# A change to a kernel

A Trainium2 kernel in raw Bass. Each change is traced through the code before it is run; then its result is given, and at the end why.

## The inputs

The reference program's inputs, by name, type and shape:

~~~text
L0_attn_a_x: float32 [1, 2048, 128]
L0_attn_a_Wq: float32 [128, 128]
L0_attn_a_Wk: float32 [128, 128]
L0_attn_a_Wv: float32 [128, 128]
L0_attn_b_Wq: float32 [128, 128]
L0_attn_b_bq: float32 [128]
L0_attn_b_Wk: float32 [128, 128]
L0_attn_b_bk: float32 [128]
L0_attn_b_Wv: float32 [128, 128]
L0_attn_b_bv: float32 [128]
L0_attn_b_Wp: float32 [128, 128]
L0_attn_b_bp: float32 [128]
L0_ffn_Wr: float32 [128, 8]
L0_ffn_br: float32 [8]
L0_ffn_W1: float32 [8, 128, 512]
L0_ffn_b1: float32 [8, 512]
L0_ffn_W2: float32 [8, 512, 128]
L0_ffn_b2: float32 [8, 128]
L1_attn_a_in_proj_w: float32 [512, 128]
L1_attn_a_conv_w: float32 [256, 1, 4]
L1_attn_a_conv_b: float32 [256]
L1_attn_a_x_proj_w: float32 [64, 256]
L1_attn_a_dt_proj_w: float32 [256, 64]
L1_attn_a_dt_proj_b: float32 [256]
L1_attn_a_A_log: float32 [256]
L1_attn_a_D: float32 [256]
L1_attn_a_out_proj_w: float32 [128, 256]
L1_attn_b_W_DQ: float32 [128, 32]
L1_attn_b_b_DQ: float32 [32]
L1_attn_b_W_UQ: float32 [32, 1024]
L1_attn_b_b_UQ: float32 [1024]
L1_attn_b_W_DKV: float32 [128, 32]
L1_attn_b_b_DKV: float32 [32]
L1_attn_b_W_UK: float32 [32, 1024]
L1_attn_b_b_UK: float32 [1024]
L1_attn_b_W_UV: float32 [32, 1024]
L1_attn_b_b_UV: float32 [1024]
L1_attn_b_W_QR: float32 [32, 256]
L1_attn_b_b_QR: float32 [256]
L1_attn_b_W_KR: float32 [128, 32]
L1_attn_b_b_KR: float32 [32]
L1_attn_b_W_O: float32 [1024, 128]
L1_attn_b_b_O: float32 [128]
L1_ffn_kernel: float32 [128, 128]
L1_ffn_bias: float32 [128]
L1_ffn_a: float32 [128, 16]
L1_ffn_b: float32 [16, 128]
L2_attn_a_W_in: float32 [128, 512]
L2_attn_a_conv_w: float32 [256, 1, 3]
L2_attn_a_conv_b: float32 [256]
L2_attn_a_W_B: float32 [256, 16]
L2_attn_a_W_C: float32 [256, 16]
L2_attn_a_A: float32 [16]
L2_attn_a_D: float32 [256]
L2_attn_a_W_out: float32 [256, 128]
L2_attn_b_wq: float32 [16, 128, 8]
L2_attn_b_bq: float32 [16, 1, 8]
L2_attn_b_wk: float32 [16, 128, 8]
L2_attn_b_bk: float32 [16, 1, 8]
L2_attn_b_wv: float32 [16, 128, 8]
L2_attn_b_bv: float32 [16, 1, 8]
L2_attn_b_wo: float32 [128, 128]
L2_attn_b_bo: float32 [128]
L2_ffn_wi: float32 [512, 128]
L2_ffn_bi: float32 [512]
L2_ffn_wo: float32 [128, 512]
L2_ffn_bo: float32 [128]
L2_ffn_lora_A: float32 [8, 16, 128]
L2_ffn_lora_B: float32 [8, 512, 16]
L2_ffn_gate_w: float32 [8, 128]
L2_ffn_gate_b: float32 [8]
L3_attn_a_Wq: float32 [128, 128]
L3_attn_a_Wk: float32 [128, 128]
L3_attn_a_Wv: float32 [128, 128]
L3_attn_a_Wkl: float32 [128, 128]
L3_attn_a_Wvl: float32 [128, 128]
L3_attn_a_haar_Wk: float32 [4, 8, 8]
L3_attn_a_haar_Wv: float32 [4, 8, 8]
L3_attn_a_haar_scale: float32 [4]
L3_attn_a_Wg: float32 [128, 256]
L3_attn_a_bg: float32 [128]
L3_attn_a_Wgo: float32 [1, 128]
L3_attn_a_bgo: float32 [1]
L3_attn_a_Wo: float32 [128, 128]
L3_attn_a_bo: float32 [128]
L3_attn_b_w_qkv: float32 [128, 384]
L3_attn_b_w_out: float32 [128, 128]
L3_attn_b_b_out: float32 [128]
L3_attn_b_mask_logits: float32 [5]
L3_ffn_gate_w: float32 [128, 8]
L3_ffn_gate_b: float32 [8]
L3_ffn_w1: float32 [8, 128, 512]
L3_ffn_b1: float32 [8, 512]
L3_ffn_w2: float32 [8, 512, 128]
L3_ffn_b2: float32 [8, 128]
~~~

## The kernel

This version passes the check below. Parts that the changes do not touch are left out, as marked.

~~~python
from contextlib import ExitStack
import numpy as np
import concourse.bass as bass
from concourse import mybir
F32 = mybir.dt.float32
BF16 = mybir.dt.bfloat16
ACT = mybir.ActivationFunctionType
ALU = mybir.AluOpType
AX = mybir.AxisListType
P = 128
T = 2048
D = 128
NT = T // P
CW = 512
NC = T // CW
TPC = CW // P
# ... lines 17 to 39 left out
    def sb(self, name, shape, dt=F32):
        return self.stack.enter_context(self.nc.sbuf_tensor(f"{self.name}_{name}", shape, dt))
# ... lines 42 to 47 left out
    def __init__(self, rows, rest, jobs, Vt, Wv, bv=None, turned=None, task=None):
        self.rows, self.rest, self.jobs, self.turned, self.Vt, self.Wv, self.bv, self.task = rows, rest, jobs, turned, Vt, Wv, bv, task
def residual_and_norm(g, pairs=None, bias=None, routed=False, first=False, jobs=(), jobs_ready=None, tables_in=None, heads=None, router=None, tokens=None):
# ... lines 51 to 53 left out
    with Stage(g, "norm") as st:
# ... lines 55 to 61 left out
        XB = 2 if tokens is None else NC
# ... lines 63 to 108 left out
        def first_part(act, n):
            if heads.turned is not None:
                act.wait_ge(turned, n + 1)
                act.activation(part(0, n), of(heads.rest, n), ACT.Identity).then_inc(first_done, 1)
# ... lines 113 to 116 left out
        def less_first(dve, n):
            dve.wait_ge(first_done, n + 1)
            rest = of(heads.rest, n)
            if heads.turned is not None:
                dve.tensor_tensor(rest, rest, part(0, n), ALU.subtract).then_inc(first_less, 1)
# ... lines 122 to 128 left out
        def second_part(act, n):
            act.wait_ge(on_dve if heads.turned is None else first_less, n + 1)
            act.activation(part(1, n), of(heads.rest, n), ACT.Identity).then_inc(second_done, 1)
        def less_second(dve, n):
            dve.wait_ge(second_done, n + 1)
            rest = of(heads.rest, n)
            dve.tensor_tensor(rest, rest, part(1, n), ALU.subtract).then_inc(second_less, 1)
# ... lines 136 to 139 left out
        with nc.Block() as block:
# ... lines 141 to 300 left out
            def _(pool):
# ... lines 302 to 312 left out
                def turn(n):
                    pool.wait_ge(on_dve, 2 * n + 2)
                    pool.tensor_tensor(of(heads.rest, n), of(heads.rest, n), of(heads.turned, n), ALU.add).then_inc(turned, 1)
                def third_part(n):
                    pool.wait_ge(second_less, n + 1)
                    pool.tensor_copy(part(2, n), of(heads.rest, n)).then_inc(third_done, 1)
# ... lines 319 to 495 left out
E_N = 8
# ... lines 497 to 499 left out
def split3(ch, dve, parts, value, rest):
    ch.link(dve.tensor_copy(parts[0], value))
    ch.link(dve.tensor_tensor(rest, value, parts[0], ALU.subtract))
    ch.link(dve.tensor_copy(parts[1], rest))
    ch.link(dve.tensor_tensor(rest, rest, parts[1], ALU.subtract))
    ch.link(dve.tensor_copy(parts[2], rest))
# ... lines 506 to 526 left out
    rows = 19
# ... lines 528 to 577 left out
    at = result_rows(n)
# ... lines 579 to 584 left out
def routed_experts(g, probability, name, b2):
    nc, W, v, X = g.nc, g.W, g.logits, g.X
    tokens, results = g.scratch["tokens"], g.scratch["results"]
    S, PICKS = SLOT_TILES, 2 * NT
    QUARTERS, PARTS = 4, 3
    PQ = PICKS // QUARTERS
    WB, XB, YB, AHEAD = 3, 10, 12, 8
# ... lines 592 to 595 left out
    with Stage(g, "routed") as st:
# ... lines 597 to 608 left out
        both = st.sb("both", [P, E_N, NT], BF16)
        upto, first = st.sb("upto", [P, E_N, NT]), st.sb("first", [P, E_N, NT])
# ... lines 611 to 616 left out
        place = st.sb("place", [P, 2, PICKS])
# ... lines 618 to 653 left out
        with nc.Block() as block:
# ... lines 655 to 804 left out
            def _(dve):
# ... lines 806 to 827 left out
                dve.tensor_tensor(in_tile[:], W["slot_tiles"].unsqueeze(1).to_broadcast([P, PICKS, S]),
                                  place[:, 0, :].unsqueeze(2).to_broadcast([P, PICKS, S]), ALU.is_equal).then_inc(in_tile_ready, 1)
                for q in range(QUARTERS):
# ... lines 831 to 834 left out
                    dve.tensor_tensor(lane[:, n, :], W["lanes"].unsqueeze(1).to_broadcast([P, PQ, P]),
                                      place[:, 1, n].unsqueeze(2).to_broadcast([P, PQ, P]), ALU.is_equal).then_inc(lane_ready, 1)
# ... lines 837 to 869 left out
                if not probability:
                    dve.wait_ge(gates_made, 2)
                    dve.tensor_reduce(gates[:], gate_table[:, 0:PARTS * S].rearrange("p (a s) -> p s a", s=S), AX.X, ALU.add).then_inc(gates_ready, 1)
# ... lines 873 to 902 left out
SETS = 3
ROW = DH + 1
SCALE = 1.0 / float(np.sqrt(DH))
def exp_steps(causal):
    if causal:
        which = [[(j, c, c) for c in range(NC)] for j in range(4)]
        which += [[(4 + i, 1, 1), (4 + i, 2, 2), (4 + i, 3, 3), (12 + i, 3, 4)] for i in range(4)]
        which += [[(8 + i, 2, 2), (8 + i, 3, 3), (9 + i, 2, 5), (9 + i, 3, 4)] for i in (0, 2)]
    else:
        which = [[(j, c, c) for c in range(NC)] for j in range(NT)]
# ... lines 913 to 915 left out
        for j, c, place in tiles:
# ... lines 917 to 922 left out
def max_units(causal):
# ... lines 924 to 926 left out
    whole = [(8 + n, 0, 1024, False) for n in range(8)]
    pairs = [(whole[4 + n], diagonal[(0, 8, 1, 9)[n]]) for n in range(4)]
    pairs += [(diagonal[low + at], diagonal[9 - low + at]) for low in (2, 3, 4) for at in (0, 8)]
    units = []
    while len(units) < 24:
        if len(units) in SINGLES:
# ... lines 933 to 939 left out
class HeadRows:
# ... lines 941 to 950 left out
        self.FILLED = 16 * sets
# ... lines 952 to 963 left out
    def copy_keys(self, eng, a):
        for i, b in enumerate(self.places[1]):
            if a == b:
                eng.dma_start(self.ks[0][DH * i:DH * (i + 1), :], self.k[a][0:DH, :]).then_inc(self.rows_in[0], 16)
# ... lines 968 to 985 left out
    n, at = 3 - a, (0, 3, 5)[a] * DH
# ... lines 987 to 989 left out
    n, at = 3 - a, (0, 3, 5)[a] * DH
# ... lines 991 to 994 left out
    rows = slice(h * DH, (h + 1) * DH)
# ... lines 996 to 1003 left out
def head_loop(g, Vt, attnT, rows, causal):
    nc = g.nc
    groups, S = exp_steps(causal)
# ... lines 1007 to 1009 left out
    units = max_units(causal)
    U = len(units)
    SB, PS = 3, 12
    AHEAD = 7 if causal else 8
# ... lines 1014 to 1025 left out
    with Stage(g, "heads") as st:
# ... lines 1027 to 1038 left out
        m, mrest = st.sb("m", [P, NT]), st.sb("mrest", [P, NT])
        mparts = st.sb("mparts", [P, 3, NT], BF16)
        mT = [st.sb(f"mT{i}", [3 * NT, P], BF16) for i in range(2)]
        m_in = [st.sem(f"m_in{i}") for i in range(SETS)]
# ... lines 1043 to 1062 left out
        with nc.Block() as block:
# ... lines 1064 to 1077 left out
            def _(sp):
# ... lines 1079 to 1090 left out
                def put_maxima(sp, h):
                    sp.wait_ge(ex_done, turned(h) + 1)
                    sp.dma_start(qs[h % SETS][TWICE:SUM_ROWS, :], mT[h % 2][:]).then_inc(m_in[h % SETS], 16)
# ... lines 1094 to 1099 left out
                sp.wait_ge(rows.filled, rows.FILLED)
# ... lines 1101 to 1123 left out
            def _(pe):
                def max_pass(xs):
# ... lines 1126 to 1140 left out
                    for x in xs:
                        _i, _half, w, diag = units[x % U]
                        if diag:
                            pe.matmul(mps[x % 2][:, w - P:w], g.ident_bf[:], g.mask_q[:], start=False, stop=True).then_inc(mx_ready, 1)
                def turn_max(h):
# ... lines 1146 to 1149 left out
                    pe.transpose(sps[e % SB][:, 0:P // 2].bitcast(BF16)[0:3 * NT, :], mparts[:].rearrange("p a t -> p (a t)"),
                                 g.ident_bf[:]).then_inc(sc_ready, 1)
                def scores(h, n, j, c, off, _place):
                    e = entry(h, n)
                    if n == 0:
                        pe.wait_ge(m_in[h % SETS], m_there(h))
# ... lines 1156 to 1161 left out
                    for low in range(0, P if diag else 0, QUAD):
                        ins = pe.matmul(sps[e % SB][low:low + QUAD, 0:P], g.ident_bf[:, low:low + QUAD], g.mask_k[:], start=False, stop=True,
                                        tile_position=(0, low))
                    ins.then_inc(sc_ready, 1)
                def product(h, s):
# ... lines 1167 to 1174 left out
                    for n, j, c, off, place in groups[s]:
                        row = 32 * (c if place < NC else place - NC)
                        p = pslot[(h * S + n) % PS][:, 0:CW - off]
                        if causal and (s == 0 or place >= NC):
# ... lines 1179 to 1186 left out
                while x < U + FIRST // 2:
# ... lines 1188 to 1190 left out
                while x < U + FIRST:
# ... lines 1192 to 1194 left out
                for h in range(HEADS):
                    for s, group in enumerate(groups):
                        for tile_of in group:
                            n = tile_of[0]
                            scores(h, *tile_of)
                            while x < due(h, n):
                                both = causal and x % U not in SINGLES
# ... lines 1202 to 1207 left out
                        late.append((h * S + group[-1][0], (h, s)))
                for _n, which in late:
                    product(*which)
                pe.wait_ge(inverted, 1)
                pe.wait_ge(spread_in, 16)
                pe.wait_ge(mx_taken, HEADS * U)
# ... lines 1214 to 1217 left out
            def _(act):
                def copy_max(h):
                    e = turned(h)
                    act.wait_ge(sc_ready, e + 1)
                    if h >= 2:
                        act.wait_ge(m_in[(h - 2) % SETS], m_there(h - 2))
                    act.activation(mT[h % 2][:], sps[e % SB][:, 0:P // 2].bitcast(BF16)[0:3 * NT, :], ACT.Identity).then_inc(ex_done, 1)
# ... lines 1225 to 1236 left out
                act.dma_start(qs[0][TWICE:SUM_ROWS, :], mT[0][:]).then_inc(m_in[0], 16)
# ... lines 1238 to 1253 left out
            def _(dve):
                def join_max(h):
                    dve.wait_ge(mx_taken, U * (h + 1))
# ... lines 1257 to 1265 left out
                for x in range(HEADS * U):
                    h, u = divmod(x, U)
                    i, half, w, _d = units[u]
# ... lines 1269 to 1294 left out
        rows = HeadRows(mem.enter_context(Stage(g, "head_rows")), SETS, TWICE, g.minus[0:3, :], True)
# ... lines 1296 to 1301 left out
        head_loop(g, Vt, attnT, rows, causal=False)
# ... lines 1303 to 1307 left out
        rows = HeadRows(mem.enter_context(Stage(g, "head_rows")), SETS, TWICE, g.minus[0:3, :], True)
# ... lines 1309 to 1326 left out
        head_loop(g, Vt, attnT, rows, causal=True)
# ... lines 1328 to 1333 left out
        rows = HeadRows(mem.enter_context(Stage(g, "head_rows")), SETS, TWICE, g.minus[0:3, :], True)
# ... lines 1335 to 1373 left out
        head_loop(g, Vt, attnT, rows, causal=False)
# ... lines 1375 to 1400 left out
        both = st.sb("both", [P, 2, DI])
# ... lines 1402 to 1729 left out
def lora_experts(g):
    nc, nT, yT, W, ready = g.nc, g.nT, g.yT, g.W, g.loaded["L2f"]
    BANKS, UNITS = 4, NC * NF
    with ExitStack() as stages:
# ... lines 1734 to 1737 left out
        st = stages.enter_context(Stage(g, "lora"))
# ... lines 1739 to 1748 left out
        with nc.Block() as block:
            @block.tensor
            def _(pe):
# ... lines 1752 to 1767 left out
                def first(u):
# ... lines 1769 to 1789 left out
                for u in range(UNITS):
# ... lines 1791 to 1794 left out
                    first(u)
# ... lines 1796 to 1807 left out
            def _(act):
# ... lines 1809 to 1811 left out
                def relu(u, which, there, done):
# ... lines 1813 to 1816 left out
                    act.activation(hr[which][u % 2][:], hps[u % BANKS][:], ACT.Relu, bias=W["L2f_bi"][:, f:f + 1]).then_inc(done, 1)
# ... lines 1818 to 1826 left out
            def _(dve):
                out = Chain(dve, o_ready)
                def masked(c, which):
                    dve.wait_ge(e_ready, 2 * c + which + 1)
                    dve.tensor_tensor(am[which][:, chunk(c)], aT[:, chunk(c)], eps[:], ALU.mult).then_inc(am_ready, 1)
# ... lines 1832 to 1851 left out
MLA_H, DC, DK = 8, 32, 128
MLA_SCALE = 1.0 / float(np.sqrt(DK + DC))
KC = 2 * DC
TRIPLE = 3 * DC
def latent_attention(g):
    nc, W, ready, nT = g.nc, g.W, g.loaded["L1b"], g.nT
    with Stage(g, "mla_mem") as mem:
        keys = mem.sb("keys", [P, T])
# ... lines 1860 to 1865 left out
        with Stage(g, "mla_loop_mem") as lm:
# ... lines 1867 to 1870 left out
            q_side = [lm.sb(f"q_side{i}", [P, CW], BF16) for i in range(2)]
            minus = lm.sb("minus", [P, P], BF16)
            residual_and_norm(g, *g.pending, jobs=[Job(keys, [(W["L1b_Wk2"], nT)], W["L1b_bk2"]),
                                                   Job(cq, [(W["L1b_Wq"], nT)], W["L1b_bq"])], jobs_ready=ready)
            with Stage(g, "mla_prep") as st:
                vps = st.ps("vps", [P, NT, DC])
                gps = st.ps("gps", [P, MLA_H, DC + 1])
# ... lines 1878 to 1883 left out
                def copies(rows, source):
                    return [(maps[rows, :, :].rearrange("p h (r a) -> p h r a", r=4), source[:, :, 0:DC].unsqueeze(2).to_broadcast([DC, MLA_H, 4, DC])),
                            (tilt[rows, :], source[:, :, DC])]
                with nc.Block() as block:
                    @block.tensor
                    def _(pe):
                        uq, uk, uv, wo = (W[f"L1b_{n}"].rearrange("p (h j) -> p h j", h=MLA_H) for n in ("UQ1T", "UKT", "UVT", "WO"))
                        for h in range(MLA_H):
                            for low in (0, KC):
                                ins = pe.matmul(gps[low:low + DC, h, :], uk[:, h, :], uq[:, h, :], start=True, stop=True, tile_position=(0, low))
                        ins.then_inc(g_ready, 1)
                        for i in range(NT):
                            ins = pe.matmul(vps[:, i, :], nT[:, tile(i)], W["L1b_Wk"][:, 0:DC], start=True, stop=True)
# ... lines 1897 to 1905 left out
                    def _(pool):
                        pool.memset(minus[:], -1.0).then_inc(cleared, 1)
                        for t in q_side:
                            pool.memset(t[:], 0.0).then_inc(cleared, 1)
                        pool.wait_ge(cleared, 3)
                        for c in range(NC):
                            r = slice(DC * c, DC * (c + 1))
                            pool.tensor_copy(queries[r, :], cq[r, chunk(c)]).then_inc(copied, 1)
                    @block.vector
                    def _(dve):
# ... lines 1916 to 1919 left out
                        dve.memset(Vt[:, :, DC:2 * DC], 1.0)
                        dve.memset(rough_q[TRIPLE:TRIPLE + 3, :], 1.0)
                        dve.wait_ge(g_ready, 1)
                        for low in (0, KC):
                            for out, value in copies(slice(low, low + DC), gps[low:low + DC, :, :]):
# ... lines 1925 to 1930 left out
                        dve.tensor_tensor(Vt[:, :, 0:DC], vps[:], W["L1b_bkv"].unsqueeze(1).to_broadcast([P, NT, DC]), ALU.add)
# ... lines 1932 to 1938 left out
                    def _(act):
                        for low in (DC, KC + DC):
                            for out, value in copies(slice(low, low + DC), rope[low:low + DC]):
# ... lines 1942 to 1951 left out
            latent_head_loop(g, kh, queries, rough_q, q_side, minus, keys, maps, tilt, Vt, pc)
        residual_and_norm(g, [(pc[0], Bm[:, 0, :]), (pc[1], Bm[:, 1, :])], ybias[:])
def latent_head_loop(g, kh, queries, rough_q, q_side, minus, keys, maps, tilt, Vt, pc):
    nc = g.nc
    S = NT * 2
    U = NT * 2
    RING = 3
    SLOTS = 10
# ... lines 1960 to 1965 stand in the diff
    DIRECT = 12
    ADDS = DIRECT - 1
    PARTS = 3 * NT
    LASTH = MLA_H - 1
    K_ROWS = TRIPLE + 3
    with Stage(g, "latent_heads") as st:
        ring = [st.ps(f"ring{i}", [P, 2 * CW]) for i in range(RING)]
        ops = st.ps("ops", [P, CW])
        misc = st.ps("misc", [P, CW])
        tps = misc[:, 0:P // 2].bitcast(BF16)
        tilt_rows = misc[:].bitcast(BF16)
        rough_k = [st.sb(f"rough_k{i}", [P, T], BF16) for i in range(2)]
        tiltT = st.sb("tiltT", [PARTS, MLA_H, P], BF16)
# ... lines 1979 to 1981 left out
        STAGED = 2 * (MLA_H - KEPT)
# ... lines 1983 to 1987 left out
        kh_in = [st.sem(f"kh_in{i}") for i in range(2)]
        tilt_rest = pslot[0][:, 0:P].rearrange("p (h t) -> p h t", h=MLA_H)
        tilt_parts = pslot[1][:].bitcast(BF16)[:, 0:MLA_H * PARTS].rearrange("p (h a t) -> p h a t", h=MLA_H, a=3)
# ... lines 1991 to 1997 stand in the diff
        (k_ready, k_copied, k_rounded, k_rest, sc_ready, ex_done, pv_done, z_done, mx_ready, mx_taken, m_split,
         m_turned, m_copied, o_copied, o_out, dve_done, dve_cleared) = (st.sem(n) for n in (
             "k_ready", "k_copied", "k_rounded", "k_rest", "sc_ready", "ex_done", "pv_done", "z_done",
             "mx_ready", "mx_taken", "m_split", "m_turned", "m_copied", "o_copied", "o_out", "dve_done", "dve_cleared"))
        tilt_ready, tilt_split_done, tilt_split, tilt_turned, tilt_scaled, tilt_copied = (st.sem(n) for n in (
            "tilt_ready", "tilt_split_done", "tilt_split", "tilt_turned", "tilt_scaled", "tilt_copied"))
# ... lines 2004 to 2006 left out
        def rows_of(h):
            return pc[h // 4][DC * (h % 4):DC * (h % 4 + 1), :]
        def slot(p, h):
            return pslot[(S * h + p) % SLOTS]
        def sums_done(h):
            return (added_last, 0) if h == LASTH else (added, ADDS * h)
        def taken(eng, p, h):
            if p // 2 < DIRECT:
# ... lines 2015 to 2035 stand in the diff
            return ring[home[place[which]]]
        def bank(which, x):
            return pair_of(which)[:, x * CW:(x + 1) * CW]
        freed = {place["score", h, p]: (ex_done, S * h + p + 1) for h in range(MLA_H) for p in range(S)}
        freed.update({place["max", h, u]: (mx_taken, U * h + u + 1) for h in range(MLA_H) for u in range(U)})
        freed.update({place["keys", h, x]: (k_rest, 2 * h + x + 1) for h in range(KEPT) for x in range(2)})
# ... lines 2042 to 2049 stand in the diff
            done, base = sums_done(h)
            eng.wait_ge(ex_done, S * h + 2 * j + x + 1)
            if j > 1:
                eng.wait_ge(done[x], base + j - 1)
            so_far = slot(x, h)[:] if j == 1 else psum[h % 2][:, x, :]
            eng.tensor_tensor(psum[h % 2][:, x, :], so_far, slot(2 * j + x, h)[:], ALU.add).then_inc(done[x], 1)
        with nc.Block() as block:
            @block.sync
            def _(sp):
                def store(sp, h):
                    sp.wait_ge(o_divided, h + 1)
                    for c in range(NC if h + 1 < MLA_H else 2):
# ... lines 2062 to 2074 stand in the diff
                    h, at = KEPT + i // 2, half_of(i % 2)
                    sp.wait_ge(staged_made, 2 * i + 2)
                    sp.dma_start(g.scratch["latent_keys"][h][:, at], staged[i % 4][0:DC, :]).then_inc(staged_out[i % 4], 16)
                    sp.wait_ge(staged_rest, i + 1)
                    sp.dma_start(g.scratch["latent_rough"][h][:, at], staged_rough[i % 4][0:TRIPLE, :]).then_inc(staged_rough_out[i % 4], 16)
# ... lines 2080 to 2088 stand in the diff
                        for i in range(4):
                            sp.wait_ge(staged_rough_out[i], 16 * STAGED // 4)
                    if h + 2 < MLA_H:
                        sp.wait_ge(sc_ready, 2 * S * h + 1)
# ... lines 2093 to 2102 left out
            def _(pool):
                for i in range(STAGED):
                    low = staged_rough[i % 4][DC:KC, :]
                    pool.wait_ge(staged_made, 2 * i + 2)
                    pool.tensor_tensor(low, staged[i % 4][DC:KC, :], low, ALU.subtract).then_inc(staged_rest, 1)
                for i in range(4):
                    pool.wait_ge(staged_rough_out[i], 16 * STAGED // 4)
                for h in range(LASTH):
# ... lines 2111 to 2116 left out
            def _(pe):
                def make_keys(h, pair):
                    wait_for_banks(pe, ("keys", h, pair))
                    for x in range(2):
                        half = slice(KC * x, KC * (x + 1))
                        pe.matmul(bank(("keys", h, pair), x), maps[half, h, :], keys[half, chunk(2 * pair + x)], start=True, stop=True).then_inc(k_ready, 1)
                def max_pair(h, u):
                    i, pair = u % NT, u // NT
                    if i == 0:
                        if h < KEPT:
                            pe.wait_ge(k_rest, 2 * h + pair + 1)
# ... lines 2128 to 2130 left out
                    for x in range(2):
                        ins = pe.matmul(bank(("max", h, u), x), rough_q[0:K_ROWS, tile(i)], rough_k[h % 2][0:K_ROWS, chunk(2 * pair + x)],
                                        start=True, stop=True)
                    ins.then_inc(mx_ready, 1)
                def turn_max(h):
# ... lines 2136 to 2145 stand in the diff
                            pe.wait_ge(kh_in[h % 2], 16 * NC * (h // 2))
                    wait_for_banks(pe, ("score", h, p))
                    for x in range(2):
                        c = 2 * (p % 2) + x
                        r = slice(DC * c, DC * (c + 1))
                        pe.matmul(bank(("score", h, p), x), kh[h % 2][r, tile(p // 2)], queries[r, :], start=True, stop=False,
                                  tile_position=(DC * c, 0))
                    for x in range(2):
                        c = 2 * (p % 2) + x
                        r = slice(DC * c, DC * (c + 1))
                        pe.matmul(bank(("score", h, p), x), minus[r, :], q_side[h % 2][r, :], start=False, stop=True,
                                  tile_position=(DC * c, 0)).then_inc(sc_ready, 1)
                def product(h, j):
# ... lines 2159 to 2167 left out
                    if j >= DIRECT:
                        for c in range(NC):
                            pe.matmul(misc[DC * c:DC * (c + 1), :], Vt[:, 0, DC:2 * DC], at[c], start=(j == DIRECT), stop=False,
                                      tile_position=(0, DC * c))
                    for c in range(NC):
                        ins = pe.matmul(ops[DC * c:DC * (c + 1), :], Vt[:, j, 0:DC], at[c], start=(j == 0), stop=(j == NT - 1),
                                        tile_position=(0, DC * c))
                    ins.then_inc(pv_done, 1)
                def denominators(h):
                    done, base = sums_done(h)
                    for x in range(2):
                        pe.wait_ge(done[x], base + ADDS)
                    for c in range(NC):
                        ins = pe.matmul(misc[DC * c:DC * (c + 1), :], Vt[:, 0, DC:2 * DC],
# ... lines 2182 to 2192 stand in the diff
                ins.then_inc(tilt_turned, 1)
                for u in range(2):
                    max_pair(0, u)
                for pair in range(2):
                    make_keys(1, pair)
                for u in range(2, U):
# ... lines 2199 to 2209 stand in the diff
                    for p in range(S):
                        scores(h, p)
                        if p % 2:
                            for unit in maxima_at(h, p - 1):
# ... lines 2214 to 2221 left out
                            denominators(h - 1)
                        if h + 1 < MLA_H and p == TURNED:
                            turn_max(h + 1)
                product(LASTH, NT - 1)
# ... lines 2226 to 2235 stand in the diff
                    act.wait_ge(k_ready, 2 * (2 * KEPT + i + 1))
                    if i == 0:
                        act.wait_ge(tilt_split, 1)
                    if i >= 4:
                        act.wait_ge(staged_rough_out[i % 4], 16 * (i // 4))
                    act.activation(staged_rough[i % 4][0:TRIPLE, :], source[0:TRIPLE, :], ACT.Identity).then_inc(staged_made, 1)
                    if i >= 4:
                        act.wait_ge(staged_out[i % 4], 16 * (i // 4))
                    act.activation(staged[i % 4][0:KC, :], source[0:KC, :], ACT.Identity).then_inc(staged_made, 1)
# ... lines 2245 to 2264 stand in the diff
                act.wait_ge(tilt_scaled, 1)
                for h in range(MLA_H):
                    for p in range(S):
# ... lines 2268 to 2283 left out
                take_product(LASTH)
                act.wait_ge(o_divided, MLA_H)
                for c in range(2, NC):
                    act.dma_start(rows_of(LASTH)[:, chunk(c)], osb[DC * c:DC * (c + 1), :]).then_inc(o_late, 16)
                act.wait_ge(o_late, 32)
            @block.vector
            def _(dve):
                LINKS = 6
                def split_tilt():
                    dve.wait_ge(tilt_ready, 1)
                    value = ops[:, 0:MLA_H * NT].rearrange("p (t h) -> p h t", h=MLA_H)
                    ch = Chain(dve, tilt_split_done)
                    split3(ch, dve, [tilt_parts[:, :, a, :] for a in range(3)], value, tilt_rest)
                    dve.nop().then_inc(tilt_split, 1)
# ... lines 2298 to 2304 stand in the diff
                    dve.tensor_reduce(mx[:, u % NT, u // NT:u // NT + 1], pair_of(("max", h, u))[:], AX.X, ALU.max).then_inc(mx_taken, 1)
                def split_max(h):
# ... lines 2307 to 2313 stand in the diff
                    at = misc[:, piece * CW // 4:(piece + 1) * CW // 4]
                    dve.reciprocal(at, at).then_inc(o_inverted, 1)
                def divide(h):
# ... lines 2317 to 2319 left out
                dve.memset(mparts[:], 0.0).then_inc(dve_cleared, 1)
                split_tilt()
                for pair in range(2):
                    rest_of_keys(0, pair)
                dve.wait_ge(dve_cleared, 1)
                for u in range(2):
                    maximum(0, u)
                for pair in range(2):
# ... lines 2328 to 2336 stand in the diff
                        if p % 2:
                            for q in (p - 1, p):
                                for unit in maxima_at(h, q):
                                    maximum(*unit)
                                    if unit[1] == U - 1:
                                        split_max(unit[0])
                        if h == LASTH and LAG <= p < 2 * DIRECT + LAG and (p - LAG) // 2:
# ... lines 2344 to 2351 left out
                for piece in range(4):
                    invert(LASTH, piece)
                divide(LASTH)
# ... lines 2355 to 2365 left out
NINE_IN = 16 * 4
LOCAL_SETS = 5
DIRECT = 2
DIRECT_IN = 16 * 6
LOCAL_FILLED = 4
def local_head_loop(g, Vt, attnT, rows_of):
# ... lines 2372 to 2374 left out
    LEAD, LAG = 8, 2
    def rows_there(h):
        first = DIRECT_IN if h % LOCAL_SETS < DIRECT else NINE_IN + (16 if h % LOCAL_SETS == LOCAL_FILLED else 0)
        return first + NINE_IN * (h // LOCAL_SETS)
    def m_there(h):
        return 16 * (h // LOCAL_SETS + 1)
    def due(n):
        return min(N, n + 1 + G + LEAD, G + 2 + 2 * (n + 1))
    TURN_AT = {2: 1, 4: 2}
    TURN_AT.update({G * h - 5: h for h in range(3, HEADS)})
    with Stage(g, "local_heads") as st:
# ... lines 2386 to 2397 left out
        mrest = st.sb("mrest", [P, NT])
        mparts = st.sb("mparts", [P, 3, NT], BF16)
        mT = [st.sb(f"mT{i}", [3 * NT, P], BF16) for i in range(2)]
        m_in = [st.sem(f"m_in{i}") for i in range(LOCAL_SETS)]
        o_out, o_more = [st.sem(f"o_out{i}") for i in range(2)], [st.sem(f"o_more{i}") for i in range(2)]
        (dve_cleared, sc_ready, ex_done, pv_done, mx_ready, mx_taken, m_split, m_turned, m_copied, o_copied, spread_in,
         inverted, spread_done, joined, v_shifted) = (st.sem(n) for n in (
             "dve_cleared", "sc_ready", "ex_done", "pv_done", "mx_ready", "mx_taken", "m_split", "m_turned",
# ... lines 2406 to 2414 left out
        with nc.Block() as block:
            @block.gpsimd
            def _(pool):
# ... lines 2418 to 2420 left out
                def split(h):
                    pool.wait_ge(mx_taken, G * (h + 1))
                    if h:
                        pool.wait_ge(m_turned, h)
                    split3(ch, pool, [mparts[:, a, :] for a in range(3)], m[h % 2][:], mrest[:])
# ... lines 2426 to 2434 left out
            def _(sp):
                def load(sp, h):
                    load_nine(g, sp, h, qs[h % LOCAL_SETS], ks[h % LOCAL_SETS], rows_in[h % LOCAL_SETS])
                def put_maxima(sp, h):
                    sp.wait_ge(m_copied, h + 1)
                    sp.dma_start(qs[h % LOCAL_SETS][PAIRS * DH:PAIRS * DH + 3, :], mT[h % 2][:]).then_inc(m_in[h % LOCAL_SETS], 16)
# ... lines 2441 to 2443 left out
                sp.wait_ge(rows_of.filled, rows_of.FILLED)
# ... lines 2445 to 2468 left out
            def _(pe):
                def max_group(n):
# ... lines 2471 to 2477 left out
                    for low in range(0, P, STRIP):
                        pe.matmul(bank[low:low + STRIP, 0:TPC * NEAR], g.ident_bf[:, low:low + STRIP], seen[:], start=True, stop=False,
# ... lines 2480 to 2487 left out
                def turn_max(h):
# ... lines 2489 to 2491 left out
                    pe.transpose(turned[:], mparts[:].rearrange("p a t -> p (a t)"), g.ident_bf[:]).then_inc(m_turned, 1)
                def scores(n):
                    h, x = divmod(n, G)
                    q, k = qs[h % LOCAL_SETS][0:PAIRS * DH + 3, :], ks[h % LOCAL_SETS][0:PAIRS * DH + 3, :]
                    if x == 0:
                        pe.wait_ge(m_in[h % LOCAL_SETS], m_there(h))
# ... lines 2498 to 2500 left out
                    for low in range(0, P, STRIP):
                        pe.matmul(s[low:low + STRIP, :], g.ident_bf[:, low:low + STRIP], seen[:], start=True, stop=False, tile_position=(0, low))
# ... lines 2503 to 2545 left out
            def _(act):
                def copy_max(h):
                    act.wait_ge(m_turned, h + 1)
                    if h >= 2:
                        act.wait_ge(m_in[(h - 2) % LOCAL_SETS], m_there(h - 2))
                    act.activation(mT[h % 2][:], turned[:], ACT.Identity).then_inc(m_copied, 1)
# ... lines 2552 to 2559 left out
                act.dma_start(qs[0][PAIRS * DH:PAIRS * DH + 3, :], mT[0][:]).then_inc(m_in[0], 16)
# ... lines 2561 to 2605 left out
RING = 5
# ... lines 2607 to 2672 left out
def linear_levels(g, qp, qtok, ntok, Wc, tri, means, own_head, fixed_in, glob):
    nc, nT = g.nc, g.nT
    with Stage(g, "linear") as st:
        tps = [st.ps(f"tps{i}", [P, 2 * CW]) for i in range(2)]
# ... lines 2677 to 2683 left out
        ktok = [st.sb(f"ktok{i}", [P, 2, P]) for i in range(RING)]
        v1 = [st.sb(f"v1_{i}", [P, 2, VH + HEADS]) for i in range(RING)]
# ... lines 2686 to 2699 left out
        LEAD = 6
        def carried(n):
            return (NT - 1) * (n // NT) + n % NT
        def of(ring, n):
            return ring[(n // 2) % RING][:, n % 2, :]
        with nc.Block() as block:
            @block.tensor
            def _(pe):
# ... lines 2708 to 2728 left out
                def prefix(n):
# ... lines 2730 to 2732 left out
                    for x in range(2):
                        ins = pe.matmul(tps[n % 2][:, chunk(x)], tri, prod[n % 3][:, chunk(x)], start=True, stop=True)
# ... lines 2735 to 2751 left out
                for p in range(LEAD // 2):
# ... lines 2753 to 2755 left out
                for n in range(STEPS):
# ... lines 2757 to 2761 left out
                    if n % 2 == 0 and n + LEAD < STEPS:
                        keys_values((n + LEAD) // 2)
                    if n % TPC == 1 and NT <= n + LEAD + 1 < STEPS:
                        mean_group((n + LEAD + 1) // TPC)
# ... lines 2766 to 2770 left out
            def _(act):
                def key_halves(p):
# ... lines 2773 to 2778 left out
                    if p >= RING:
                        act.wait_ge(den_ready, 2 * (p - RING) + 2)
                        act.wait_ge(state_summed, carried(2 * (p - RING) + 1) + (0 if (2 * (p - RING) + 1) % NT == NT - 1 else 1))
                    act.activation(v1[p % RING][:, :, 0:VH], kvps[:, :, P:2 * P], ACT.Identity).then_inc(v_ready, 1)
# ... lines 2783 to 2799 left out
                act.wait_ge(ones_set, RING)
                for p in range(LEAD // 2):
                    key_halves(p)
                for n in range(STEPS):
                    if n >= 2 and (n - 2) % NT:
                        copy_earlier(n - 2)
                    if n % 2 == 0 and n + LEAD < STEPS:
                        key_halves((n + LEAD) // 2)
                    if n % TPC == 1 and NT <= n + LEAD + 1 < STEPS:
                        copy_mean((n + LEAD + 1) // TPC)
# ... lines 2810 to 2812 left out
            def _(dve):
                def queries(n):
                    return qtok[:, tile(n % NT)].rearrange("p (h d) -> p h d", d=DH)
                def times_queries(n):
# ... lines 2817 to 2819 left out
                    dve.tensor_tensor(terms[n % 4][:, 0:VH, 0:DH].rearrange("p (e h) d -> p e h d", h=HEADS),
                                      tps[n % 2][:].rearrange("p (e h d) -> p e h d", h=HEADS, d=DH),
# ... lines 2822 to 2861 left out
            def _(pool):
                def keys(p):
                    pool.wait_ge(rounded, 2 * p + 2)
                    pool.wait_ge(r_ready, p + 1)
                    if p >= RING:
                        pool.wait_ge(den_ready, 2 * (p - RING) + 2)
                        pool.wait_ge(state_summed, carried(2 * (p - RING) + 1) + (0 if (2 * (p - RING) + 1) % NT == NT - 1 else 1))
                    pool.tensor_tensor(ktok[p % RING][:], e[p % 2][:], r[p % 2][:], ALU.add).then_inc(k_ready, 1)
# ... lines 2870 to 2895 left out
                pool.wait_ge(ones_set, RING)
                for p in range(2):
                    keys(p)
                for n in range(STEPS):
                    products(n)
                    if n % 2 and n + 3 < STEPS:
                        keys((n + 3) // 2)
# ... lines 2903 to 2993 left out
SCRATCH = [("latent_keys", (MLA_H, DC, T), F32), ("latent_rough", (MLA_H, 3 * DC, T), BF16), ("q_parts", (5, P, T), BF16), ("k_parts", (3, P, T), BF16),
           ("tokens", (T, D), F32), ("results", (2 * T + SLOT_TILES * P, D), F32)]
def layout(a):
    groups = {}
    def put(group, name, rows):
        rows = np.asarray(rows)
        groups.setdefault(group, []).append((name, rows.reshape(rows.shape[0], -1)))
# ... lines 3001 to 3083 left out
    rope = np.concatenate([b["W_QR"], b["b_QR"][None]]).reshape(DC + 1, MLA_H, DC).transpose(2, 1, 0).reshape(DC, MLA_H * (DC + 1))
# ... lines 3085 to 3093 left out
    for level in range(LEVELS):
        for n in ("haar_Wk", "haar_Wv"):
# ... lines 3096 to 3098 left out
            haar.append(full[:, by_column] if n == "haar_Wv" else full)
# ... lines 3100 to 3130 left out
def hale_fixed():
    s, t = np.arange(P)[:, None], np.arange(P)[None, :]
    parts = [(s <= t) * 1.0]
    for level in range(LEVELS):
        size = 2 ** (level + 1)
        parts.append(np.where((s <= t) & (s // size == t // size), (np.float32(1.0) / (t % size + 1).astype(np.float32)), 0.0))
    parts.append(np.kron(np.eye(HEADS), np.ones((DH, 1))))
# ... lines 3138 to 3164 left out
def shape_constants():
# ... lines 3166 to 3183 left out
    pair = np.zeros((3 * P, 32))
# ... lines 3185 to 3198 left out
        def sb(name, shape, dt=F32):
            return ctx.enter_context(nc.sbuf_tensor(name, shape, dt))
# ... lines 3201 to 3215 left out
        at = 0
        for name, rows, cols in const_cols:
# ... lines 3218 to 3223 left out
        g.ident_bf = sb("ident_bf", [P, P], BF16)
# ... lines 3225 to 3253 left out
                    dve.tensor_copy(t[0:32, :], g.W["pair"][:, i * P:(i + 1) * P])
# ... lines 3255 to 3300 left out
        at = 0
        for _, rows in members:
# ... lines 3303 to 3308 left out
    at, const_cols = 0, []
# ... lines 3310 to 3321 left out
~~~

## The check

Each version is built for the chip and then run in the instruction-level simulator with its race detector on. The run must end, and the outputs must be finite and agree with the reference within bounds. A version can fail by a data race, a semaphore race, a deadlock, NaN or inf, wrong values, a read of memory that it has not written, or a refusal by the build. The simulator fills memory that was never written with NaN and refuses most reads of bytes that still belong to an earlier tile. The race detector takes semaphore waits and drains, with what follows from them, as order. Queue order serves between TensorE's matmuls and transposes, except in the row-tile case below; on another engine it does not order a compute instruction's write after an earlier compute instruction's read, whatever the distance. It also counts as data races, when nothing orders them, two engines on one PSUM bank and 32-partition quadrant, reads included; two matmuls from different row tiles of one tiling mode into one bank and quadrant; and two Pool instructions in which different Q7 cores both read or both write the same 16 partitions, the cores being counted from each operand's start partition. A wait on an engine's compute instruction covers its earlier compute instructions. Most reads of SBUF or PSUM bytes last written under another tensor's name are refused, padding included.

## Change 1, to the kernel above

~~~diff
--- before.py
+++ after.py
@@ -1960,6 +1960,8 @@
     AHEAD = 10
     SUMS = 9
     KEPT = 2
+    LEAD = 4
+    FILLED = (AHEAD - LEAD)
     TURNED = 25
     LAG = 3
     INVERT = (11, 12, 13, 14)
@@ -1991,7 +1993,7 @@
         osb = st.sb("osb", [P, CW])
         mx = st.sb("mx", [P, NT, 2])
         m, mrest = misc[:, P:P + NT], misc[:, P + NT:P + 2 * NT]
-        mparts = st.sb("mparts", [P, P // NT, NT], BF16)
+        mparts = st.sb("mparts", [P, P], BF16)
         mT = [st.sb(f"mT{i}", [P, P], BF16) for i in range(2)]
         m_in = [st.sem(f"m_in{i}") for i in range(2)]
         tilt_in = [st.sem(f"tilt_in{i}") for i in range(2)]
@@ -2015,21 +2017,36 @@
                 done, base = sums_done(h)
                 eng.wait_ge(done[p % 2], base + max(1, p // 2))
         def maxima_at(h, p):
-            v = h * U + p + AHEAD
-            return [(1 + v // U, v % U)] if v < U * LASTH else []
+            j = p // 2
+            if h == 0 and j < FILLED:
+                vs = [LEAD + 3 * j] if p % 2 == 0 else [LEAD + 3 * j + 1, LEAD + 3 * j + 2]
+            else:
+                vs = [h * U + p + AHEAD]
+            return [(1 + v // U, v % U) for v in vs if v < U * LASTH]
         STAGE_AT = {4 + 2 * i: i for i in range(STAGED)}
-        passes = [("keys", 0, 0), ("keys", 0, 1)] + [("max", 0, u) for u in range(2)] + [("keys", 1, 0), ("keys", 1, 1)]
-        for u in range(2, U):
-            passes += [("keys", KEPT + STAGE_AT[u] // 2, STAGE_AT[u] % 2)] if u in STAGE_AT else []
+        passes = [("keys", 0, 0), ("keys", 0, 1)] + [("max", 0, u) for u in range(2)] + [("keys", 1, 0), ("keys", 1, 1)] + [("max", 0, u) for u in (2, 3)]
+        home = [n % RING for n in range(len(passes))]
+        for u in range(4, U):
+            if u in STAGE_AT:
+                passes.append(("keys", KEPT + STAGE_AT[u] // 2, STAGE_AT[u] % 2))
+                home.append((STAGE_AT[u] + 2) % RING)
             passes.append(("max", 0, u))
-        passes += [("max", 1, u) for u in range(AHEAD)]
-        home = [n % RING for n in range(len(passes))]
+            home.append((home[-1] + 1) % RING)
+        for u in range(LEAD):
+            passes.append(("max", 1, u))
+            home.append((home[-1] + 1) % RING)
+        named = {home[-3]: 0, home[-2]: 2, home[-1]: 1}
+        home = [named[n] for n in home]
+        first = 0
         for h in range(MLA_H):
             for j in range(NT):
                 units = maxima_at(h, 2 * j) + maxima_at(h, 2 * j + 1)
                 passes += [("score", h, 2 * j), ("score", h, 2 * j + 1)] + [("max", *unit) for unit in units]
-                first = j % 2
-                home += [first, 2, 1 - first, first] if units else [(2 * j) % RING, (2 * j + 1) % RING]
+                if units:
+                    home += [first, 2] + [1 - first, first, 1 - first][:len(units)]
+                    first = first if len(units) == 3 else 1 - first
+                else:
+                    home += [(2 * j) % RING, (2 * j + 1) % RING]
         place = {which: n for n, which in enumerate(passes)}
         previous = [max((m for m in range(n) if home[m] == home[n]), default=None) for n in range(len(passes))]
         def pair_of(which):
@@ -2042,8 +2059,11 @@
         freed.update({place["keys", KEPT + i // 2, i % 2]: (staged_made, 2 * i + 2) for i in range(STAGED)})
         assert sorted(freed) == list(range(len(passes)))
         def wait_for_banks(pe, which):
-            if previous[place[which]] is not None:
-                pe.wait_ge(*freed[previous[place[which]]])
+            old = previous[place[which]]
+            if old is not None:
+                pe.wait_ge(*freed[old])
+                if passes[old][0] == "keys" and passes[old][1] < KEPT:
+                    pe.wait_ge(k_copied, 2 * passes[old][1] + passes[old][2] + 1)
         def half_of(pair):
             return slice(2 * CW * pair, 2 * CW * (pair + 1))
         def add_pair(eng, h, j, x):
@@ -2062,13 +2082,13 @@
                         q = DC * c
                         sp.dma_start(rows_of(h)[:, chunk(c)], osb[q:q + DC, :]).then_inc(o_out, 16)
                 def load_tilt(h):
+                    sp.wait_ge(tilt_copied, 1 if h < 2 else 2)
                     sp.dma_start(rough_k[h % 2][TRIPLE:K_ROWS, :], tiltT[:, h, :]).then_inc(tilt_in[h % 2], 16)
                 def load_keys(h):
                     for c in range(NC):
                         sp.dma_start(kh[h % 2][DC * c:DC * (c + 1), :], g.scratch["latent_keys"][h]).then_inc(kh_in[h % 2], 16)
                 def load_rough(h):
                     sp.dma_start(rough_k[h % 2][0:TRIPLE, :], g.scratch["latent_rough"][h]).then_inc(tilt_in[h % 2], 16)
-                sp.wait_ge(tilt_copied, 1)
                 load_tilt(0)
                 load_tilt(1)
                 for i in range(STAGED):
@@ -2080,9 +2100,7 @@
                 for h in range(MLA_H):
                     sp.wait_ge(m_copied, h + 1)
                     for c in range(NC):
-                        for a in range(3):
-                            at = a * NT + TPC * c
-                            sp.dma_start(q_side[h % 2][DC * c + a:DC * c + a + 1, :], mT[h % 2][at:at + TPC, :]).then_inc(m_in[h % 2], 16)
+                        sp.dma_start(q_side[h % 2][DC * c:DC * c + 3, :], mT[h % 2][3 * TPC * c:3 * TPC * (c + 1), :]).then_inc(m_in[h % 2], 16)
                     if h == 0:
                         for i in range(4):
                             sp.wait_ge(staged_out[i], 16 * STAGED // 4)
@@ -2136,10 +2154,10 @@
                     pe.wait_ge(m_split, h + 1)
                     if h >= 2:
                         pe.wait_ge(o_divided, h - 1)
-                    pe.transpose(tps, mparts[:].rearrange("p a t -> p (a t)"), g.ident_bf[:]).then_inc(m_turned, 1)
+                    pe.transpose(tps, mparts[:], g.ident_bf[:]).then_inc(m_turned, 1)
                 def scores(h, p):
                     if p == 0:
-                        pe.wait_ge(m_in[h % 2], 16 * 3 * NC * (h // 2 + 1))
+                        pe.wait_ge(m_in[h % 2], 16 * NC * (h // 2 + 1))
                         if h < KEPT:
                             pe.wait_ge(k_copied, 2 * h + 2)
                         else:
@@ -2182,11 +2200,11 @@
                                         psum[h % 2][:, c // 2, (c % 2) * CW:(c % 2 + 1) * CW],
                                         start=False, stop=True, tile_position=(0, DC * c))
                     ins.then_inc(z_done, 1)
-                for pair in range(2):
-                    make_keys(0, pair)
                 for t in range(NT):
                     ins = pe.matmul(ops[:, 8 * t:8 * (t + 1)], keys[0:KC, tile(t)], tilt[0:KC, :], start=True, stop=True)
                 ins.then_inc(tilt_ready, 1)
+                for pair in range(2):
+                    make_keys(0, pair)
                 pe.wait_ge(tilt_split, 1)
                 for h in range(MLA_H):
                     ins = pe.transpose(tilt_rows[0:PARTS, h * P:(h + 1) * P], tilt_parts[:, h].rearrange("p a t -> p (a t)"), g.ident_bf[:])
@@ -2199,11 +2217,11 @@
                     if u in STAGE_AT:
                         make_keys(KEPT + STAGE_AT[u] // 2, STAGE_AT[u] % 2)
                     max_pair(0, u)
-                for u in range(AHEAD // 2):
+                for u in range(2):
                     max_pair(1, u)
-                pe.wait_ge(tilt_copied, 1)
+                pe.wait_ge(tilt_copied, 2)
                 turn_max(0)
-                for u in range(AHEAD // 2, AHEAD):
+                for u in range(2, LEAD):
                     max_pair(1, u)
                 pe.wait_ge(tilt_scaled, 1)
                 for h in range(MLA_H):
@@ -2226,10 +2244,12 @@
                 denominators(LASTH)
             @block.scalar
             def _(act):
-                def take_keys(h, pair):
+                def round_keys(h, pair):
                     at, n = half_of(pair), 2 * h + pair + 1
                     act.wait_ge(k_ready, 2 * n)
                     act.activation(rough_k[h % 2][0:TRIPLE, at], pair_of(("keys", h, pair))[0:TRIPLE, :], ACT.Identity).then_inc(k_rounded, 1)
+                def copy_keys(h, pair):
+                    at = half_of(pair)
                     act.activation(kh[h % 2][:, at], pair_of(("keys", h, pair))[:], ACT.Identity).then_inc(k_copied, 1)
                 def stage_keys(i):
                     source = pair_of(("keys", KEPT + i // 2, i % 2))
@@ -2245,20 +2265,25 @@
                 def copy_max(h):
                     act.wait_ge(m_turned, h + 1)
                     if h >= 2:
-                        act.wait_ge(m_in[h % 2], 16 * 3 * NC * (h // 2))
+                        act.wait_ge(m_in[h % 2], 16 * NC * (h // 2))
                     act.activation(mT[h % 2][:], tps, ACT.Identity).then_inc(m_copied, 1)
                 def take_product(h):
                     act.wait_ge(pv_done, NT * (h + 1))
                     if h:
                         act.wait_ge(o_out, 16 * NC * h)
                     act.activation(osb[:], ops[:], ACT.Identity).then_inc(o_copied, 1)
-                for pair in range(2):
-                    take_keys(0, pair)
+                round_keys(0, 0)
+                round_keys(0, 1)
+                rows = tilt_rows[0:PARTS, :].rearrange("p (h q) -> p h q", q=P)
                 act.wait_ge(tilt_turned, 1)
-                act.activation(tiltT[:], tilt_rows[0:PARTS, :].rearrange("p (h q) -> p h q", q=P), ACT.Identity).then_inc(tilt_copied, 1)
+                act.activation(tiltT[:, 0:2, :], rows[:, 0:2, :], ACT.Identity).then_inc(tilt_copied, 1)
+                copy_keys(0, 0)
+                copy_keys(0, 1)
+                act.activation(tiltT[:, 2:MLA_H, :], rows[:, 2:MLA_H, :], ACT.Identity).then_inc(tilt_copied, 1)
                 act.activation(tilt_bias[:], ops[:, 0:MLA_H * NT].rearrange("p (t h) -> p h t", h=MLA_H), ACT.Identity, scale=MLA_SCALE).then_inc(tilt_scaled, 1)
                 for pair in range(2):
-                    take_keys(1, pair)
+                    round_keys(1, pair)
+                    copy_keys(1, pair)
                 for i in range(STAGED):
                     stage_keys(i)
                 copy_max(0)
@@ -2298,7 +2323,6 @@
                 def rest_of_keys(h, pair):
                     dve.wait_ge(k_rounded, 2 * h + pair + 1)
                     low = rough_k[h % 2][DC:KC, half_of(pair)]
-                    dve.wait_ge(k_copied, 2 * h + pair + 1)
                     dve.tensor_tensor(low, pair_of(("keys", h, pair))[DC:KC, :], low, ALU.subtract).then_inc(k_rest, 1)
                 def maximum(h, u):
                     dve.wait_ge(mx_ready, U * h + u + 1)
@@ -2307,7 +2331,9 @@
                     dve.wait_ge(mx_taken, U * (h + 1))
                     ch = Chain(dve, dve_done, base=LINKS * h)
                     ch.link(dve.tensor_reduce(m, mx[:], AX.X, ALU.max))
-                    split3(ch, dve, [mparts[:, a, :] for a in range(3)], m, mrest)
+                    by_chunk = mparts[:, 0:PARTS].rearrange("p (c a t) -> p c a t", c=NC, a=3)
+                    whole, rest = (at.rearrange("p (c t) -> p c t", c=NC) for at in (m, mrest))
+                    split3(ch, dve, [by_chunk[:, :, a, :] for a in range(3)], whole, rest)
                     assert ch.n == LINKS
                     dve.nop().then_inc(m_split, 1)
                 def invert(h, piece):
@@ -2328,9 +2354,9 @@
                     rest_of_keys(1, pair)
                 for u in range(2, U):
                     maximum(0, u)
-                dve.wait_ge(tilt_copied, 1)
+                dve.wait_ge(tilt_copied, 2)
                 split_max(0)
-                for u in range(AHEAD):
+                for u in range(LEAD):
                     maximum(1, u)
                 for h in range(MLA_H):
                     for p in range(S):
~~~

### Trace

1. The hunks in order.
   - `LEAD = 4`, `FILLED = 6` are added.
   - `mparts` becomes `[P, P]` BF16 (same 128 columns).
   - `maxima_at`, `passes` and `home` are rewritten, giving new ring pairs for keys, maxima and scores.
   - `wait_for_banks` gains a wait on `k_copied` after a kept key pair.
   - `load_tilt` takes the wait on `tilt_copied`, 1 for h < 2 and 2 otherwise.
   - The `q_side` loads go from three one-row DMAs per chunk to one three-row DMA. `m_in` counts go from `16 * 3 * NC` to `16 * NC`.
   - The transpose reads `mparts[:]`.
   - On TensorE the tilt matmuls into `ops` move before `make_keys(0, pair)`, and the lead of head 1 falls from 10 units to 4.
   - On ScalarE `take_keys` is split into `round_keys` and `copy_keys`, and the copy of `tiltT` is split in two.
   - On VectorE `rest_of_keys` loses `dve.wait_ge(k_copied, ...)`; `split_max` writes parts by chunk; the wait becomes `tilt_copied` 2; `range(LEAD)` replaces `range(AHEAD)`.

2. Is the unit order complete? Units 0 to 3 of head 1 go before the loop. At h = 0, j = 0 the units are 4, 5, 6; j = 3 gives 13, 14, 15; j = 5 gives 19, 20, 21. Then p = 12 gives v = 22 and p = 13 gives 23, so nothing is skipped or doubled. Unit 31 falls at p = 21, before `TURNED = 25`. At h = 6, `v < 224` holds up to p = 21, an odd p, so every j has two units or none. VectorE runs the same lists in the same order. This closes.

3. Do the home lists match? The first eight entries are 0, 1, 2, 0, 1, 2, 0, 1: keys (0,0), keys (0,1), max (0,0), max (0,1), keys (1,0), keys (1,1), max (0,2), max (0,3). At u = 4, stage 0 takes pair 2, max 4 takes 0 and max 5 takes 1. At u = 6, stage 1 takes `(1 + 2) % 3` = 0, max 6 takes 1 and max 7 takes 2. The last stage, 11 at u = 26, takes 13 % 3 = 1. The last three entries are consecutive modulo 3, so `named` is a permutation. With three units the loop adds five homes for five passes; with two, four for four. Each reuse waits on `previous`, computed from the same list, so the assignment is consistent.

4. Can the start deadlock? TensorE issues tilt, keys (0,0) and keys (0,1), then waits for `tilt_split`. VectorE reaches `split_tilt()` first and needs only `tilt_ready`. ScalarE rounds both key pairs, waits `tilt_turned`, copies `tiltT[:, 0:2, :]`, then the keys. `max_pair(0, 0)` needs `k_rest` 1, which needs `k_rounded` 1. Max (0,1) reuses pair 0 and needs `k_rest` 1 and `k_copied` 1, both supplied by steps already released. Keys (1,0) needs `k_rest` 2 and `k_copied` 2; keys (1,1) needs `mx_taken` 1. No cycle shows in the printed lines.

5. Is the new `q_side` layout right? `by_chunk` places part a, tile t of chunk c at column 12c + 4a + t of `mparts`. After the transpose that is a row of `mT`. For c = 1, rows 12 to 23 are read as twelve rows of 128 and written as three rows of 512: row a receives rows 4a to 4a + 3 in sequence. That is tiles 4c to 4c + 3 of part a, as before. One DMA per chunk gives 4 × 16 = 64 per head, matching `16 * NC`. Columns 48 to 127 come from `dve.memset(mparts[:], 0.0)`. This holds.

6. Are the split tilt copies covered? Heads 0 and 1 need only the first copy, and `load_tilt` waits for 1. Heads from 2 up wait for 2. `split_max(0)` writes `m` in `misc`, the bank that ScalarE reads as `tilt_rows`; VectorE waits for `tilt_copied` 2 first, and so does TensorE before `turn_max(0)`. These are ordered.

7. Who reads a kept key pair, and in what order? `round_keys(1, 0)` waits `k_ready` 6, reads the pair's partitions 0:96 and increments `k_rounded` to 3. The next ScalarE instruction is `copy_keys(1, 0)`:
   `act.activation(kh[h % 2][:, at], pair_of(("keys", h, pair))[:], ACT.Identity).then_inc(k_copied, 1)`
   It reads all 128 partitions of both banks and waits for nothing on VectorE. Meanwhile VectorE runs
   `dve.wait_ge(k_rounded, 2 * h + pair + 1)`
   then
   `dve.tensor_tensor(low, pair_of(("keys", h, pair))[DC:KC, :], low, ALU.subtract).then_inc(k_rest, 1)`
   which reads partitions 32:64 of the same two banks. Does anything order the two reads? The removed line `dve.wait_ge(k_copied, 2 * h + pair + 1)` did. With it gone, `k_rounded` = 3 releases VectorE while ScalarE's copy is the next item on its own queue.

8. Might the new wait in `wait_for_banks` order them? It stops TensorE from overwriting the pair before both readers are done. It guards the later matmul, not the readers against each other, and no ScalarE line waits on `k_rest` before the copy of head 1. So the copy and the subtraction are unordered: two engines, one bank, quadrant 32:64.

9. Is a pair of reads harmless? The Trainium skill's PSUM page says that ScalarE and VectorE on one bank and quadrant at once raise `PSUM_COLLISION`, two reads included. The check likewise counts reads. The different SBUF destinations, `kh` and `rough_k`, do not matter.

10. Does head 0 have the same gap? `copy_keys(0, 0)` follows `act.wait_ge(tilt_turned, 1)`. That covers `split_tilt`, because TensorE waited for `tilt_split`. `rest_of_keys(0, pair)` comes after `split_tilt()` on VectorE and needs only `k_rounded`, so `tilt_turned` does not cover it. VectorE may read pair 0 while ScalarE copies it, with the first tilt copy merely delaying ScalarE in time. The pair is unordered here as well, so the earliest meeting is in head 0 or, on actual overlap, in head 1.

11. Do the remaining places add anything? The new transpose input has 128 columns, and it and the `mparts` operands have legal dtypes. `tilt_copied`, `k_copied` and `m_in` are each incremented by one engine's instructions or by per-slot DMAs as before, so no new semaphore clash appears. SBUF growth is nil.

12. Weighing: the schedule, homes and data layout hold, so finite correct values would be expected from the arithmetic. The fault ranked first is the missing order between ScalarE's `copy_keys` and VectorE's `rest_of_keys` on the same PSUM banks, with no semaphore path either way for heads 0 and 1. It exists on every schedule as an unordered pair, and in head 1 both reads are released by nearly the same event. The forecast is a data race reported on a ring bank.

Verdict before the run: it fails with a data race (chance of passing: 5 in 100).

### Result

The version failed with a data race.

~~~text
PsumBankConflict: PSUM bank conflict (core 0): Activation READ(21_latent_heads_ring0) and the earlier DVE READ(21_latent_heads_ring0) both use PSUM bank 0, partitions 32-63, and nothing orders them: the earlier instruction is DVE instruction #1365 and engine Activation is only synchronized with DVE instructions through #1364.
Prior Instruction I-24088 : DVE TensorTensor wait:S[21_latent_heads_k_rounded]>=1 out=[dt.bfloat16@21_latent_heads_rough_k0_set+65536:[[2048, 32], [1, 1024]]] in=[dt.float32@21_latent_heads_ring0_set+32768:[[1024, 32], [1, 1024]], dt.bfloat16@21_latent_heads_rough_k0_set+65536:[[2048, 32], [1, 1024]]] op=AluOpType.subtract  update:S[21_latent_heads_k_rest]++1
Current Instruction I-23006 : ACT Activation out=[dt.float32@18_mla_loop_mem_kh0_set:[[2048, 128], [1, 1024]]] in=[dt.float32@21_latent_heads_ring0_set:[[1024, 128], [1, 1024]], 0, 1, 0] func=ActivationFunctionType.Identity  update:S[21_latent_heads_k_copied]++1
~~~

## Trying a fix

Steps 7, 8 and 10 found this; the message is step 10's head 0 case. DVE I-24088 (#1365) is `rest_of_keys(0, 0)`, Activation I-23006 is `copy_keys(0, 0)`; bank 0, partitions 32-63. The repair makes `copy_keys`, for both heads, wait for its pair's `k_rest`.

~~~diff
--- before.py
+++ after.py
@@ -2251,4 +2251,5 @@
                 def copy_keys(h, pair):
                     at = half_of(pair)
+                    act.wait_ge(k_rest, 2 * h + pair + 1)
                     act.activation(kh[h % 2][:, at], pair_of(("keys", h, pair))[:], ACT.Identity).then_inc(k_copied, 1)
                 def stage_keys(i):
~~~

Counts 1 to 4 of `k_rest` put every kept pair's copy after VectorE's subtraction, which needs only the earlier rounding and finished work, so no cycle appears: the copy of head 1 waits for maxima that need only head 0's copies. The early subtraction is kept. `wait_for_banks` still covers the copy. The remaining risk is a fault in the new ring order or the three-row `m_in` loads that the first race hid. Chance of passing: 82 in 100.

The patched version passed the check.

The run confirms that `k_rest` orders both heads' copies after the subtractions and that the kept ring order and three-row loads pass; the patched version was not run on a chip. It cures the fault, giving up the overlap of copy and subtraction within a pair; ScalarE's later instructions, such as the second copy of `tiltT` and `round_keys(1, 1)`, now also stand behind those waits. The forecast's "need only head 0's copies" is too narrow: `max_pair(0, 0)` also needs `k_rest` 1. With the copy last, `freed`'s `k_rest` wait is redundant, not wrong; no other place needs mending.

## Why change 1 failed

The rule that decides the case stands in the check and on the Trainium skill's PSUM page: two engines on one bank and 32-partition quadrant need an order, reads included. Before the change, `dve.wait_ge(k_copied, 2 * h + pair + 1)` in `rest_of_keys` gave it, copy first and subtraction second.

On a chip, overlapping reads raise `PSUM_COLLISION` and mostly return wrong data, by the PSUM page. Whether these two overlap on a chip is not run, but nothing prevents it in the failing version.

The trace in hindsight. The forecast of a data race was right and by the right cause. Step 7 found the removed wait and the shared quadrant for head 1; step 10 carried it to head 0 and saw that `tilt_turned` does not cover `rest_of_keys`. Step 8's claim that the wait in `wait_for_banks` guards only the later matmul agrees with the code. The recounts in steps 2, 3 and 5 hold: 4 + 18 units by p = 11, 22 at p = 12, last unit 31 at p = 21, and 4 × 16 = 64 per head. The patched version bears out steps 2, 3, 5 and 6 for the simulator, since it keeps those schedules and layouts. It bears on step 4 less directly: it keeps the waits named there and adds one on ScalarE, and the start still does not deadlock. Step 11 named no second fault, and the run showed none.

To carry over. When a wait between two engines that access one PSUM bank and 32-partition quadrant is removed, check that something else still orders the two accesses, even where both are reads or they touch different bytes.
